# A change to a kernel

A Trainium2 kernel in raw Bass. Each change is traced through the code before it is run; then its result is given, and at the end why.

## The inputs

From the reference program:

~~~python
kernel_name = 'mk_xattn_ffn_d4_seqx_r8_2a48ef'
~~~

The reference program's inputs, by name, type and shape:

~~~text
x: float32 [4, 512, 128]
ctx_1024: float32 [4, 77, 128]
mask_Bx1xSxS2_bk1: bool [4, 1, 512, 77]
mask_BxS2_ik0: int32 [4, 77]
mask_1x1xSxS2_bk0: bool [1, 1, 512, 77]
L0_xattn_Wq: float32 [128, 128]
L0_xattn_bq: float32 [128]
L0_xattn_Wk: float32 [128, 128]
L0_xattn_bk: float32 [128]
L0_xattn_Wv: float32 [128, 128]
L0_xattn_bv: float32 [128]
L0_xattn_Wo: float32 [128, 128]
L0_xattn_bo: float32 [128]
L0_ffn_ln_gamma: float32 [128]
L0_ffn_ln_beta: float32 [128]
L0_ffn_gate_w: float32 [8, 128]
L0_ffn_w1: float32 [8, 256, 128]
L0_ffn_w2: float32 [8, 128, 256]
L1_xattn_q_w: float32 [128, 128]
L1_xattn_q_b: float32 [128]
L1_xattn_k_w: float32 [128, 128]
L1_xattn_k_b: float32 [128]
L1_xattn_v_w: float32 [128, 128]
L1_xattn_v_b: float32 [128]
L1_ffn_Wg: float32 [8, 128, 512]
L1_ffn_Wu: float32 [8, 128, 512]
L1_ffn_Wd: float32 [8, 512, 128]
L2_xattn_Wq: float32 [128, 128]
L2_xattn_Wk: float32 [128, 128]
L2_xattn_Wv: float32 [128, 128]
L2_xattn_Wo: float32 [128, 128]
L2_ffn_w1_shared: float32 [128, 512]
L2_ffn_w2_shared: float32 [512, 128]
L2_ffn_w1_routed: float32 [8, 128, 512]
L2_ffn_w2_routed: float32 [8, 512, 128]
L2_ffn_w_router: float32 [128, 8]
L3_xattn_gamma_media: float32 [128]
L3_xattn_beta_media: float32 [128]
L3_xattn_gamma_lat: float32 [128]
L3_xattn_beta_lat: float32 [128]
L3_xattn_Wq: float32 [128, 1024]
L3_xattn_bq: float32 [1024]
L3_xattn_Wkv: float32 [128, 2048]
L3_xattn_bkv: float32 [2048]
L3_xattn_Wo: float32 [1024, 128]
L3_xattn_bo: float32 [128]
L3_ffn_gate_w: float32 [128, 8]
L3_ffn_w1: float32 [8, 128, 512]
L3_ffn_w3: float32 [8, 128, 512]
L3_ffn_w2: float32 [8, 512, 128]
~~~

## The kernel

This version passes the check below. Parts that the changes do not touch are left out, as marked.

~~~python
import concourse.bass as bass
from concourse import mybir
from contextlib import ExitStack
PHASES = 8
B, S, D = 4, 512, 128
KC = 77
P = 128
NT = B * S // P
TB = 4
NB = NT // TB
EPS = 1e-5
NE = 8
H, HD = 16, 8
HG = 4
NG = H // HG
GW = HG * KC
NCH = 3
CH = -(-GW // NCH)
GWP = NCH * CH
VC = HD + 1
NEG = -1e30
LH, LD = 8, 128
KEYS = S + KC
KP = KC + 1
KW = S + KP
# ... lines 26 to 32 stand in the diff
          f0, f1, f2, f3, xw, xcols, out):
    f32, f32r, bf16 = mybir.dt.float32, mybir.dt.float32r, mybir.dt.bfloat16
    i32, u8 = mybir.dt.int32, mybir.dt.uint8
    ALU = mybir.AluOpType
    ACT = mybir.ActivationFunctionType
    AX = mybir.AxisListType
    ds = bass.ds
    stack = ExitStack()
    with stack:
        def sb(name, shape, dt=f32):
            return stack.enter_context(nc.sbuf_tensor(name, shape, dt))
        def sem(name):
            return stack.enter_context(nc.semaphore(name))
        psum = stack.enter_context(nc.psum_tensor("psum", [P, 8 * 512], f32))
        def bank(n, width=512):
            return psum[:, n * 512:n * 512 + width]
        x = sb("x", [P, NT, D])
        xh = sb("xh", [P, NB * KW], f32r)
        xl = sb("xl", [P, NB * KW], f32r)
# ... lines 52 to 58 stand in the diff
        nhv = sb("nhv", [P, NT])
        seed = sb("seed", [P, NT], i32)
        rstd = sb("rstd", [P, NT])
        rtmp = sb("rtmp", [P, NT])
        rstd2 = sb("rstd2", [P, NT])
        ctxT = sb("ctxT", [P, B * KC])
        aw = sb("aw", [P, 11 * P])
        wqh = sb("wqh", [P, 3 * P], f32r)
# ... lines 67 to 89 stand in the diff
        m1f = shared[:, 1024:1024 + B * KC].rearrange("p (b k) -> p b k", k=KC)
        m2u = shared[:, 1536:1536 + TB * KC // 4].bitcast(u8).rearrange("p (t k) -> p t k", k=KC)
        shifted = [shared[:, s * NG * GW:(s + 1) * NG * GW].rearrange("p (g k) -> p g k", g=NG)
# ... lines 93 to 109 stand in the diff
        combs = [shared[:, s * NT * P:(s + 1) * NT * P] for s in range(3)]
        gw = sb("gw", [P, 3, NE])
        gwg = sb("gwg", [P, NE])
# ... lines 113 to 130 left out
        xwT = shared[:, 4096:4096 + 3 * 512]
        crow = wraw[0:KC, 2048:2048 + B * D].rearrange("k (b d) -> k b d", b=B)
# ... lines 133 to 140 stand in the diff
        xprob = [shared[:, s * KW:s * KW + KEYS] for s in range(XS)]
        wsum = sb("wsum", [P, NT])
        comb = sb("comb", [P, NT, NE])
        combT = shared[0:NE, 0:NT * P]
        one_rows = sb("one_rows", [NT, P])
        comb_dram = [nc.dram_tensor(f"comb_dram{n}", [NE + 1, NT * P], f32, kind="Internal").ap() for n in range(3)]
        x_loaded, ctx_loaded, small_loaded = sem("x_loaded"), sem("ctx_loaded"), sem("small_loaded")
# ... lines 148 to 151 left out
        xn_ready, xT_ps, xh_done, xl_done = sem("xn_ready"), sem("xT_ps"), sem("xh_done"), sem("xl_done")
        x_done = sem("x_done")
        k_ps, k_free, kh_done, kl_done = sem("k_ps"), sem("k_free"), sem("kh_done"), sem("kl_done")
# ... lines 155 to 161 stand in the diff
        o_used, ont_ready, ot_done, out_ready, x_upd = (
            sem("o_used"), sem("ont_ready"), sem("ot_done"), sem("out_ready"), sem("x_upd"))
# ... lines 164 to 178 left out
        stats_done = sem("stats_done")
# ... lines 180 to 183 left out
            def link(self, ins):
                self.n += 1
                ins.then_inc(self.sem, 1)
                self.eng.wait_ge(self.sem, self.base + self.n)
            def enter(self, i, each):
                self.outer, self.each = self.base + self.n, each
                self.base, self.n = i * each + self.outer, 0
            def leave(self, times):
                assert self.n == self.each, (self.n, self.each)
                self.base, self.n = self.outer + times * self.each, 0
# ... lines 194 to 250 left out
        split_before = {item: sum(it[0] != "y" for it in in_order[:j]) for j, item in enumerate(in_order)}
        def score_tile(n):
            return 4 * (n // 5) + n % 5 if n < SLOTS and n % 5 < 4 else None
        def key_cols(b, t):
# ... lines 255 to 260 stand in the diff
            return ap.broadcast_to([n if d == at else size for d, size in enumerate(ap.shape)])
        @block.sync
        def _(sp):
            sp.dma_start(ctxT[:], ctx_t).then_inc(ctx_loaded, 16)
# ... lines 265 to 271 stand in the diff
            sp.dma_start(x[:], x_in.rearrange("b (t p) d -> p (b t) d", p=P)).then_inc(x_loaded, 16)
            sp.dma_start(gw[:], gates.rearrange("p (n e) -> p n e", n=3)).then_inc(late_loaded, 16)
            sp.dma_start(xc[:], xcols).then_inc(late_loaded, 16)
            sp.dma_start(crow, ctx_rows.rearrange("b k d -> k b d")).then_inc(late_loaded, 16)
# ... lines 276 to 282 stand in the diff
                if routed:
                    sp.wait_ge(consts, 1)
                    sp.dma_start(comb_dram[f.route][NE, :].rearrange("(a n) -> a n", n=P), one_rows[:]
                                 ).then_inc(comb_stored, 16)
                if f.index > 1:
                    sp.wait_ge(x_done, weights_free(f))
                else:
                    sp.wait_ge(cols_ps, 1)
                with sp.Fori(0, f.iters) as i:
                    for s in range(f.U):
                        sp.wait_ge(f.split, i * f.U + (s + 1))
# ... lines 294 to 298 left out
                    for s in range(f.U if routed else 0):
                        sp.wait_ge(f.y_used, i * f.NS + (s + 1) * NB)
                        sp.dma_start(combs[s],
                                     comb_dram[f.route][ds(i * f.U + s, 1), :].broadcast_to([P, NT * P])).then_inc(f.cb_in[s], 16)
            sp.wait_ge(x_done, len(phases))
            sp.dma_start(out.rearrange("b (t p) d -> p (b t) d", p=P), x[:]).then_inc(out_stored, 16)
            sp.wait_ge(out_stored, 16)
        @block.gpsimd
        def _(pool):
            st = Steps(pool, pool_step)
            g = nc.gpsimd
            g.memset(ident[:], 0.0)
# ... lines 311 to 330 stand in the diff
            st.link(g.affine_select(out=spread, in_=spread, compare_op=ALU.not_equal, fill=1.0, base=0,
                                    pattern=[[0, HG], [-1, KC]], channel_multiplier=1))
            for j in range(NCH):
                g.affine_select(out=cmask[:, j], in_=cmask[:, j], compare_op=ALU.is_ge, fill=0.0,
                                base=KC - 1 - CH * j, pattern=[[0, NG], [KC, HG]], channel_multiplier=-1)
            st.link(g.affine_select(out=tri[:], in_=tri[:], compare_op=ALU.is_ge, fill=0.0, base=-1,
                                    pattern=[[1, NE], [-1, NE]], channel_multiplier=0))
# ... lines 338 to 341 left out
            def clear_yacc(n):
                pool.wait_ge(xT_ps, NB * (n + 1))
                pool.sem_inc(pool_turn, 1)
                g.memset(yacc, 0.0).then_inc(yacc_zero, 1)
# ... lines 346 to 362 stand in the diff
                        pool.wait_ge(x_rec, m + 1)
                        g.tensor_scalar(xprob[m % XS], xprob[m % XS], xrd[:, z], 1.0, ALU.mult, ALU.mult
                                        ).then_inc(x_norm, 1)
                else:
                    for s in range(f.U):
                        pool.sem_inc(f.split, 1)
# ... lines 369 to 384 left out
        def _(act):
# ... lines 386 to 407 left out
            for n, (kind, f) in enumerate(phases):
# ... lines 409 to 418 left out
                if kind == "wide":
# ... lines 420 to 434 left out
                    def softmax(m):
                        u = m // 4
                        act.wait_ge(xs_max, m + 1)
                        if u >= 2:
                            act.wait_ge(xt_ready, 5 * (u - 1))
                        z = slice(m % XS, m % XS + 1)
                        o = 2 * (m % 2) * 512 + 512 - K0
                        a.activation(xprob[m % XS], psum[:, o:o + KEYS], ACT.Exp,
                                     bias=xnm[:, z], accum_out=xsum[:, z]).then_inc(x_exp, 1)
# ... lines 444 to 450 left out
                    def result(b):
# ... lines 452 to 454 left out
                        a.activation(act_out[b % 2][:], bank(7), ACT.Identity, bias=ycol[:]).then_inc(xo_done, 1)
                    for item in first_items:
                        high(item)
                    for n in range(SLOTS + ATTEND + 2):
# ... lines 459 to 462 left out
                        for item in slot_items[n]:
                            high(item)
                        if n >= ATTEND and (n - ATTEND) % (5 * LH) == 5 * LH - 1:
# ... lines 466 to 499 stand in the diff
                        a.activation(lexp[:], lsub[:], ACT.Exp).then_inc(lexp_ready, 1)
                        for b in range(NB):
# ... lines 502 to 508 left out
                    if f.gated:
                        act.sem_inc(f.g_used, 2)
                    with act.Fori(0, f.iters) as i:
# ... lines 512 to 519 left out
                        def high(k):
                            if f.gated:
                                act.wait_ge(f.hf_done, i * f.NK + (k + 3))
                            else:
                                act.wait_ge(f.g_used, i * f.NK + (k + 1))
                            act.wait_ge(f.h_used, i * f.NK + (f.NK + k - 3))
                            a.activation(hh[k % 4], h_bank(f, k), ACT.Copy).then_inc(f.hh_done, 1)
# ... lines 527 to 532 left out
        def _(dve):
# ... lines 534 to 538 left out
            for l, c in enumerate((0, 2, None)):
# ... lines 540 to 549 left out
                v.tensor_tensor(vall[:, l, :].rearrange("k (b d) -> k b d", b=B),
                                bank(1)[0:KC, :].rearrange("k (b d) -> k b d", b=B),
                                bcast(prows[0:KC, l, :], B, 1), ALU.add).then_inc(v_done, 1)
                dve.wait_ge(kh_done, l + 1)
                v.tensor_tensor(kl[:, l, :], kf, kh[:, l, :].bitcast(f32), ALU.subtract).then_inc(kl_done, 1)
            dve.wait_ge(wq_hi, 1)
            for l, c in enumerate((0, 4, 7)):
                ins = v.tensor_tensor(wql[:, l * P:(l + 1) * P], aw[:, c * P:(c + 1) * P],
# ... lines 558 to 571 stand in the diff
            dve.wait_ge(late_loaded, 48)
            st.link(v.tensor_scalar(gwg[:], gw[:, 0, :], pcols[:, 4:5], None, ALU.mult))
# ... lines 574 to 578 left out
            v.tensor_scalar(betaB[:], betaB[:], pcols[:, 5:6], None, ALU.mult).then_inc(gate_done, 1)
# ... lines 580 to 624 left out
            for n, (kind, f) in enumerate(phases):
# ... lines 626 to 663 left out
                    if b + 2 < NB:
                        normalise(b + 2)
# ... lines 666 to 672 stand in the diff
                            hi, lw = ((ah, al), (bh, bl))[j]
                            v.scalar_tensor_tensor(lw[:, c], bank(4 + 2 * r + j), 1.0 if j else LD ** -0.5,
# ... lines 675 to 749 stand in the diff
                        what, k, t = item
                        if what == "y":
                            dve.wait_ge(yT_ps, NB * FF[7] + k + 1)
                            xb = x[:, k * TB:(k + 1) * TB, :]
# ... lines 754 to 756 left out
                            dve.sem_inc(pj_lo, 1)
# ... lines 758 to 831 left out
                        def low(k):
                            if f.gated:
                                dve.wait_ge(f.g_used, i * f.NK + (k + 3))
                                dve.wait_ge(f.u_ready, i * f.NK + (k + 1))
                                v.tensor_tensor(h_bank(f, k), act_out[k % 2][:], h_bank(f, k), ALU.mult
                                                ).then_inc(f.hf_done, 1)
# ... lines 838 to 869 left out
        def _(pe):
            mm = nc.tensor.matmul
            def mm3(dst, lh, ll, rh, rl, start=True, stop=True):
                mm(dst, ll, rh, start=start, stop=False)
                mm(dst, lh, rl, start=False, stop=False)
                return mm(dst, lh, rh, start=False, stop=stop)
# ... lines 876 to 929 left out
            for n, (kind, f) in enumerate(phases):
                for b in range(NB):
                    pe.wait_ge(xn_ready, NB * n + b + 1)
                    for t in range(TB):
                        ins = nc.tensor.transpose(bank(b)[:, t * P:(t + 1) * P], xn[:, b * TB + t, :], ident[:])
                    ins.then_inc(xT_ps, 1)
# ... lines 936 to 1027 stand in the diff
                    def project(item):
                        what, k, t = item
                        j = place[item]
# ... lines 1031 to 1049 left out
                    def scores(m):
                        u, qt = m // 4, m % 4
                        b = u // LH
                        if qt == 0:
                            pe.wait_ge(pj_lo, place[("q", u, 0)] + 1)
                        if m >= 2:
                            pe.wait_ge(x_exp, m - 1)
                        q = slice(qt * P, (qt + 1) * P)
                        o = 2 * (m % 2)
                        for dst, c in ((bank(o)[:, 512 - K0:512], slice(b * KW, b * KW + K0)),
                                       (bank(o + 1, KW - K0), slice(b * KW + K0, (b + 1) * KW))):
                            ins = mm3(dst, wqx[u % 3][:, q], wqxl[u % 3][:, q], xh[:, c], xl[:, c])
                        ins.then_inc(xs_ready, 1)
                    def turn(k):
                        u, j = k // 5, k % 5
                        if j == 0:
                            pe.wait_ge(x_norm, 4 * u + 4)
                        if k >= 2:
                            pe.wait_ge(xt_lo, k - 1)
                        r = key_rows(j)
                        for qt in range(4):
                            ins = nc.tensor.transpose(
                                bank(5 + k % 2)[r, qt * P:(qt + 1) * P],
                                xprob[(4 * u + qt) % XS][:, j * P:j * P + r.stop], ident[:])
                        ins.then_inc(xt_ready, 1)
# ... lines 1075 to 1214 left out
~~~

## The check

Each version is built for the chip and then run in the instruction-level simulator with its race detector on. The run must end, and the outputs must be finite and agree with the reference within bounds. A version can fail by a data race, a semaphore race, a deadlock, NaN or inf, wrong values, a read of memory that it has not written, or a refusal by the build. The simulator fills memory that was never written with NaN and refuses most reads of bytes that still belong to an earlier tile.

## Change 1, to the kernel above

~~~diff
--- before.py
+++ after.py
@@ -26,7 +26,7 @@
 K0 = 296
 NU = LH * NB
 XS = 8
-CREDIT = 4096
+KS = 96
 class Experts:
     pass
 def build(nc, x_in, ctx_t, ctx_rows, mask0, mask1, mask2, attn_w, cols, rows, gates,
@@ -52,7 +52,6 @@
         xn = sb("xn", [P, NT, D])
         ident = sb("ident", [P, P])
         identb = sb("identb", [P, P], bf16)
-        ones_row = sb("ones_row", [1, P])
         stats = sb("stats", [P, NT, 6])
         mv = sb("mv", [P, NT, 2])
         vpe = sb("vpe", [P, NT])
@@ -67,23 +66,21 @@
         wql = sb("wql", [P, 3 * P], f32r)
         pcols = sb("pcols", [P, 8])
         prows = sb("prows", [P, 3, D])
-        worow = sb("worow", [1, D])
-        kh = sb("kh", [P, 3, B * KC], f32r)
-        kl = sb("kl", [P, 3, B * KC], f32r)
+        bo = sb("bo", [P, D])
+        k3 = sb("k3", [P, 3 * NG * B * KC], f32r)
         vall = sb("vall", [KC, 3, B * D])
-        hmask = sb("hmask", [P, H])
+        hm32 = sb("hm32", [KS, HG])
         cmask = sb("cmask", [CH, NCH, NG, HG])
         spreadp = sb("spreadp", [KC, GWP])
         spread = spreadp[:, 0:GW].rearrange("k (h c) -> k h c", h=HG)
         kb = sb("kb", [P, 10 * S], f32r)
-        kbh = [kb[:, s * H * KC:(s + 1) * H * KC] for s in range(2)]
-        kbl = [kb[:, (2 + s) * H * KC:(3 + s) * H * KC] for s in range(2)]
+        kst = kb[0:KS, 0:B * NG * GW].rearrange("r (b g h k) -> r b g h k", b=B, g=NG, h=HG)
         vx = [sb(f"vx{s}", [CH, NCH, H, VC]) for s in range(2)]
-        qh = [sb(f"qh{s}", [P, S], f32r) for s in range(2)]
-        ql = [sb(f"ql{s}", [P, S], f32r) for s in range(2)]
-        maskneg = sb("maskneg", [P, 3, NT, KC], bf16)
+        qh = sb("qh", [P, S], f32r)
+        ql = sb("ql", [P, S], f32r)
+        maskneg = sb("maskneg", [P, NT + 2 * TB, KC], bf16)
         seen = sb("seen", [P, B])
-        smax = sb("smax", [P, 2, HG])
+        smax = sb("smax", [P, 2, 2 * HG])
         shared = sb("shared", [P, 3 * NT * P])
         m0u = shared[:, 0:NT * KC // 4].bitcast(u8).rearrange("p (t k) -> p t k", k=KC)
         m1i = shared[:, 512:512 + B * KC].bitcast(i32).rearrange("p (b k) -> p b k", k=KC)
@@ -93,17 +90,18 @@
                    for s in range(2)]
         probs = [shared[:, 2 * NG * GW + s * NG * GWP:2 * NG * GW + (s + 1) * NG * GWP]
                  .rearrange("p (g k) -> p g k", g=NG) for s in range(2)]
-        pT = [sb(f"pT{s}", [CH, NCH * P]) for s in range(2)]
+        act_out = [sb(f"act_out{s}", [P, 512]) for s in range(2)]
+        pT = [sb(f"pT{s}", [CH, NCH * P])[:, :] for s in range(2)] + [act_out[s][0:CH, 0:NCH * P] for s in range(2)]
         rden = sb("rden", [P, H])
         onorm = [sb(f"onorm{s}", [P, H, HD]) for s in range(2)]
         wraw = sb("wraw", [P, 3072])
         kf = wraw[:, 2560:2560 + B * KC]
         wh = sb("wh", [P, 3072], f32r)
         wl = sb("wl", [P, 3072], f32r)
-        act_out = [sb(f"act_out{s}", [P, 512]) for s in range(2)]
-        qf = act_out[0][:, :]
-        oT = sb("oT", [P, P])[:, :]
+        oT = [act_out[s][:, 384:512] for s in range(2)]
+        kh, kl = wh[:, 0:3 * B * KC].rearrange("p (l k) -> p l k", l=3), wl[:, 0:3 * B * KC].rearrange("p (l k) -> p l k", l=3)
         hhl = sb("hhl", [P, 8 * 512], f32r)
+        qst = [hhl[0:KS, s * NG * S:(s + 1) * NG * S].rearrange("r (g q) -> r g q", g=NG) for s in range(2)]
         hh = [hhl[:, s * 512:(s + 1) * 512] for s in range(4)]
         hl = [hhl[:, (4 + s) * 512:(5 + s) * 512] for s in range(4)]
         yacc = xn[:, :, :].rearrange("p t d -> p (t d)")
@@ -133,8 +131,8 @@
         med = sb("med", [P, B * KC])
         xg = [shared[:, XS * KW + s * 512:XS * KW + (s + 1) * 512] for s in range(2)]
         vo = [[wh[:, 0:5 * 512], wl[:, 0:5 * 512]], [kb[:, 0:5 * 512], kb[:, 5 * 512:10 * 512]]]
-        wqx = [qh[0][:], qh[1][:], kh[:, :, :].rearrange("p l k -> p (l k)")[:, 0:S]]
-        wqxl = [ql[0][:], ql[1][:], kl[:, :, :].rearrange("p l k -> p (l k)")[:, 0:S]]
+        wqx = [qh[:, :], k3[:, 0:S], k3[:, S:2 * S]]
+        wqxl = [ql[:, :], k3[:, 2 * S:3 * S], k3[:, 3 * S:4 * S]]
         xsum = sb("xsum", [P, XS])
         xnm = sb("xnm", [P, XS])
         xrd = sb("xrd", [P, XS])
@@ -155,7 +153,8 @@
         v_ps, v_done = sem("v_ps"), sem("v_done")
         wq_hi, wq_lo = sem("wq_hi"), sem("wq_lo")
         mask_done = sem("mask_done")
-        q_ps, q_evac, qh_done, q_ready = sem("q_ps"), sem("q_evac"), sem("qh_done"), sem("q_ready")
+        q_ps, qh_done, q_ready, qst_in = sem("q_ps"), sem("qh_done"), sem("q_ready"), [sem(f"qst_in{s}") for s in range(2)]
+        k3_in, bo_added = [sem(f"k3_in{l}") for l in range(3)], sem("bo_added")
         vx_ps, vx_ready, kb_ready = sem("vx_ps"), sem("vx_ready"), sem("kb_ready")
         s_ready, s_used, p_ready = sem("s_ready"), sem("s_used"), sem("p_ready")
         pt_ready, pt_done, pv_done = sem("pt_ready"), sem("pt_done"), sem("pv_done")
@@ -255,6 +254,20 @@
             return slice(b * KW + t * P, b * KW + (t + 1) * P) if t < 4 else slice(b * KW + S, b * KW + S + KC)
         def key_rows(t):
             return slice(0, P if t < 4 else KC)
+        NSTEP = 2 * NT
+        DRAIN = 10
+        def prep_after(n):
+            return n // 8 + 1 if n % 8 == 1 and n // 8 + 1 < B else None
+        ring = {("q", 0): 0}
+        for n in range(NSTEP):
+            ring[("s", n)] = len(ring)
+            if prep_after(n) is not None:
+                ring[("q", prep_after(n))] = len(ring)
+        in_ring = {r: item for item, r in ring.items()}
+        def queries_stacked(eng, nth):
+            eng.wait_ge(qst_in[nth % 2], 16 * 12 * (nth // 2 + 1))
+        def mask_of(l, t):
+            return t if l == 0 else NT + t // TB if l == 1 else NT + TB + t % TB
         block = stack.enter_context(nc.Block())
         def bcast(ap, n, at):
             ap = ap.unsqueeze(at)
@@ -265,7 +278,7 @@
             sp.dma_start(aw[:], attn_w).then_inc(ctx_loaded, 16)
             sp.dma_start(pcols[:], cols).then_inc(small_loaded, 16)
             sp.dma_start(prows[:, 0:2, :], bcast(rows[0:2, :], P, 0)).then_inc(small_loaded, 16)
-            sp.dma_start(worow[:], rows[2:3, :]).then_inc(small_loaded, 16)
+            sp.dma_start(bo[:], rows[2:3, :].broadcast_to([P, D])).then_inc(small_loaded, 16)
             sp.dma_start(m0u, mask0.rearrange("b o (t p) k -> p (b o t) k", p=P)).then_inc(mask_loaded, 16)
             sp.dma_start(m1i, bcast(mask1, P, 0)).then_inc(mask_loaded, 16)
             sp.dma_start(m2u, mask2.rearrange("b o (t p) k -> p (b o t) k", p=P)).then_inc(mask_loaded, 16)
@@ -276,7 +289,25 @@
             for r in range(2):
                 sp.dma_start(xwraw[r].rearrange("p (e n) -> p e n", e=4),
                              xw[r * 4:(r + 1) * 4, :, :].rearrange("e p n -> p e n")).then_inc(xw_in[r], 16)
+            for l in range(3):
+                sp.wait_ge(kl_done, l + 1)
+                for j, src in enumerate((kh, kh, kl)):
+                    for g in range(NG):
+                        c = (l * NG + g) * B * KC
+                        sp.dma_start(k3[32 * j:32 * (j + 1), c:c + B * KC].bitcast(f32),
+                                     src[32 * g:32 * (g + 1), l, :].bitcast(f32)).then_inc(k3_in[l], 16)
+            def stack_queries(l):
+                for b in range(B):
+                    sp.wait_ge(q_ready, B * l + b + 1)
+                    if b >= 2:
+                        sp.wait_ge(s_ready, NSTEP * l + 8 * (b - 1))
+                    for j, src in enumerate((qh, ql, qh)):
+                        for g in range(NG):
+                            sp.dma_start(qst[b % 2][32 * j:32 * (j + 1), g, :].bitcast(f32),
+                                         src[32 * g:32 * (g + 1), :].bitcast(f32)).then_inc(qst_in[b % 2], 16)
             for kind, f in phases:
+                if kind == "attn":
+                    stack_queries(f)
                 if kind != "ffn":
                     continue
                 routed = f.route is not None
@@ -311,20 +342,22 @@
             g.memset(identb[:], 0.0)
             for w in (xh, xl):
                 g.memset(w[:, NT * P:].bitcast(f32), 0.0)
-            g.memset(ones_row[:], 1.0)
             g.memset(one_rows[:], 1.0)
-            g.memset(hmask[:], 1.0)
+            g.memset(hm32[:], 1.0)
             g.memset(cmask[:], 1.0)
             g.memset(spreadp[:], 0.0)
             g.memset(prows[:, 2, :], 0.0)
             st.link(g.memset(tri[:], 1.0))
             for m in (ident, identb):
-                g.affine_select(out=m[:], in_=m[:], compare_op=ALU.not_equal, fill=1.0, base=0,
-                                pattern=[[-1, P]], channel_multiplier=1)
-            st.link(g.affine_select(out=hmask[:], in_=hmask[:], compare_op=ALU.is_ge, fill=0.0, base=0,
-                                    pattern=[[-HD, H]], channel_multiplier=1))
-            g.affine_select(out=hmask[:], in_=hmask[:], compare_op=ALU.is_ge, fill=0.0, base=HD - 1,
-                            pattern=[[HD, H]], channel_multiplier=-1)
+                ins = g.affine_select(out=m[:], in_=m[:], compare_op=ALU.not_equal, fill=1.0, base=0,
+                                      pattern=[[-1, P]], channel_multiplier=1)
+            st.link(ins)
+            for j in range(3):
+                hm = hm32[32 * j:32 * (j + 1), :]
+                st.link(g.affine_select(out=hm, in_=hm, compare_op=ALU.is_ge, fill=0.0, base=0,
+                                        pattern=[[-HD, HG]], channel_multiplier=1))
+                st.link(g.affine_select(out=hm, in_=hm, compare_op=ALU.is_ge, fill=0.0, base=HD - 1,
+                                        pattern=[[HD, HG]], channel_multiplier=-1))
             for j in range(NCH):
                 g.affine_select(out=cmask[:, j], in_=cmask[:, j], compare_op=ALU.is_ge, fill=0.0,
                                 base=CH * j, pattern=[[0, NG], [-KC, HG]], channel_multiplier=1)
@@ -346,17 +379,19 @@
             for n, (kind, f) in enumerate(phases):
                 if kind == "attn":
                     l = f
-                    pool.wait_ge(kl_done, l + 1)
-                    with pool.Fori(0, 2) as i:
-                        for s in range(2):
-                            it = i + 2 * l
-                            pool.wait_ge(s_ready, it * 32 + (CREDIT + 16 * (s + 1) - 32))
-                            for src, dst in ((kh, kbh), (kl, kbl)):
-                                ins = g.tensor_tensor(
-                                    out=dst[s].rearrange("p (h k) -> p h k", h=H),
-                                    in0=bcast(src[:, l, ds(i * 2 * KC + s * KC, KC)].bitcast(f32), H, 1),
-                                    in1=bcast(hmask[:], KC, 2), op=ALU.mult)
-                            ins.then_inc(kb_ready, 1)
+                    pool.wait_ge(k3_in[l], 16 * 12)
+                    if l:
+                        pool.wait_ge(s_ready, NSTEP * l)
+                    for b in range(B):
+                        k = k3[0:KS, l * NG * B * KC:(l + 1) * NG * B * KC].bitcast(f32).rearrange(
+                            "r (g b k) -> r g b k", g=NG, b=B)[:, :, b, :]
+                        g.tensor_tensor(out=kst[:, b], in0=bcast(k, HG, 2), in1=bcast(bcast(hm32[:], NG, 1), KC, 3),
+                                        op=ALU.mult).then_inc(kb_ready, 1)
+                    if l == 0:
+                        for b in range(B):
+                            pool.wait_ge(xn_ready, b + 1)
+                            xb = x[:, b * TB:(b + 1) * TB, :]
+                            g.tensor_tensor(out=xb, in0=xb, in1=bcast(bo[:], TB, 1), op=ALU.add).then_inc(bo_added, 1)
                 elif kind == "wide":
                     for m in range(4 * NU):
                         z = slice(m % XS, m % XS + 1)
@@ -466,34 +501,43 @@
                             result((n - ATTEND) // (5 * LH))
                 if kind == "attn":
                     l, lo = f, (0 if f == 0 else 1)
-                    with act.Fori(0, 2) as i:
-                        it, io = i + 2 * l, i + 2 * lo
-                        def prep(s):
-                            act.wait_ge(q_evac, it * 2 + (s + 1))
-                            a.activation(qh[s][:], qf, ACT.Copy).then_inc(qh_done, 1)
-                        def copy_pT(n):
-                            act.wait_ge(pt_ready, it * 32 + (n + 1))
-                            if n >= 2:
-                                act.wait_ge(pv_done, it * 32 + (n - 1))
-                            a.activation(pT[n % 2][:], bank(2 + n % 2, NCH * P)[0:CH, :], ACT.Copy
-                                         ).then_inc(pt_done, 1)
-                        def copy_oT(t):
-                            act.wait_ge(ont_ready, io * 8 + (t + 1))
-                            a.activation(oT, bank(6)[:, 0:P], ACT.Copy).then_inc(ot_done, 1)
-                        prep(0)
-                        for t in range(8 + 2):
-                            if t == 2:
-                                prep(1)
-                            for gr in range(NG):
-                                if 1 <= t < 9:
-                                    copy_pT(4 * (t - 1) + gr)
-                                if gr == 1 and t >= 2 and l != 1:
-                                    copy_oT(t - 2)
-                            if t < 8:
-                                act.wait_ge(s_used, it * 32 + (CREDIT + 4 * t + 4))
-                                a.activation(probs[t % 2][:, :, 0:GW], shifted[t % 2][:], ACT.Exp
-                                             ).then_inc(p_ready, 1)
-                        act.wait_ge(x_upd, it * 8 + 8)
+                    def high(b):
+                        act.wait_ge(q_ps, B * l + b + 1)
+                        if b or l:
+                            queries_stacked(act, B * l + b - 1)
+                        o = 2 * (ring[("q", b)] % 2)
+                        if l < 2:
+                            ins = a.activation(qh[:], bank(o), ACT.Identity, bias=pcols[:, 2 * l:2 * l + 1])
+                        else:
+                            ins = a.activation(qh[:], bank(o), ACT.Copy)
+                        ins.then_inc(qh_done, 1)
+                    def softmax(n):
+                        act.wait_ge(s_used, NSTEP * l + n + 1)
+                        if n >= 4:
+                            act.wait_ge(pt_ready, 2 * (NSTEP * l + n - 3))
+                        t, g = n // 2, slice(2 * (n % 2), 2 * (n % 2) + 2)
+                        a.activation(probs[t % 2][:, g, 0:GW], shifted[t % 2][:, g, :], ACT.Exp).then_inc(p_ready, 1)
+                    def copy_pT(k):
+                        act.wait_ge(pt_ready, 2 * NSTEP * l + k + 1)
+                        if k >= 4:
+                            act.wait_ge(pv_done, 2 * NSTEP * l + k - 3)
+                        a.activation(pT[k % 4], bank(4 + k % 2, NCH * P)[0:CH, :], ACT.Copy).then_inc(pt_done, 1)
+                    def copy_oT(t):
+                        act.wait_ge(ont_ready, NT * lo + t + 1)
+                        if t >= 2:
+                            act.wait_ge(out_ready, NT * lo + t - 1)
+                        a.activation(oT[t % 2], bank(7)[:, 0:P], ACT.Copy).then_inc(ot_done, 1)
+                    high(0)
+                    for n in range(NSTEP + DRAIN):
+                        if 1 <= n <= NSTEP:
+                            softmax(n - 1)
+                        if 0 <= n - 2 < NSTEP:
+                            copy_pT(2 * (n - 2))
+                            copy_pT(2 * (n - 2) + 1)
+                        if n % 2 and 0 <= (n - 5) // 2 < NT and l != 1:
+                            copy_oT((n - 5) // 2)
+                        if n < NSTEP and prep_after(n) is not None:
+                            high(prep_after(n))
                 if kind == "ffn":
                     if f.route is not None:
                         act.wait_ge(lsub_ready, f.route + 1)
@@ -558,14 +602,11 @@
                                       wqh[:, l * P:(l + 1) * P].bitcast(f32), ALU.subtract)
             ins.then_inc(wq_lo, 1)
             dve.wait_ge(mask_loaded, 48)
-            v.tensor_scalar(maskneg[:, 0], m0u, NEG, None, ALU.mult)
+            v.tensor_scalar(maskneg[:, 0:NT], m0u, NEG, None, ALU.mult)
             st.link(v.tensor_scalar(m1f, m1i, 0.0, None, ALU.is_gt))
             v.tensor_reduce(seen[:], m1f, AX.X, ALU.min)
-            for b in range(B):
-                v.tensor_scalar(maskneg[:, 1, b * TB:(b + 1) * TB], bcast(m1f[:, b], TB, 1), NEG, None, ALU.mult)
-            for b in range(B):
-                ins = v.tensor_scalar(maskneg[:, 2, b * TB:(b + 1) * TB], m2u, -NEG, NEG, ALU.mult, ALU.add)
-            st.link(ins)
+            v.tensor_scalar(maskneg[:, NT:NT + TB], m1f, NEG, None, ALU.mult)
+            st.link(v.tensor_scalar(maskneg[:, NT + TB:NT + 2 * TB], m2u, -NEG, NEG, ALU.mult, ALU.add))
             st.link(v.tensor_scalar(seen[:], seen[:], -1.0, 1.0, ALU.mult, ALU.add))
             st.link(v.reciprocal(rden[:, 0:B], seen[:]))
             v.tensor_tensor(seen[:], seen[:], rden[:, 0:B], ALU.mult).then_inc(mask_done, 1)
@@ -666,7 +707,6 @@
                 if kind == "attn":
                     l, lo = f, (0 if f == 0 else 1)
                     if l == 0:
-                        dve.sem_inc(s_used, CREDIT)
                         dve.wait_ge(ab_hi, 4)
                         for r, j in ((1, 1), (0, 0), (0, 1), (1, 0)):
                             c = slice(r * 512, (r + 1) * 512)
@@ -675,75 +715,73 @@
                                                    hi[:, c].bitcast(f32), ALU.mult, ALU.subtract).then_inc(ab_lo, 1)
                     for s in range(2):
                         st.link(v.memset(probs[s][:, :, GW:GWP], 0.0))
-                    per = 8 * (4 + 1) + (8 if l == 1 else 0)
-                    with dve.Fori(0, 2) as i:
-                        st.enter(i, per)
-                        it, io = i + 2 * l, i + 2 * lo
-                        def prep(s):
-                            dve.wait_ge(q_ps, it * 2 + (s + 1))
-                            if s:
-                                dve.wait_ge(q_ready, it * 2 + s)
-                            if l < 2:
-                                ins = v.tensor_scalar(qf, bank(7), pcols[:, 2 * l:2 * l + 1], None, ALU.add)
-                            else:
-                                ins = v.tensor_copy(qf, bank(7))
-                            ins.then_inc(q_evac, 1)
-                            dve.wait_ge(qh_done, it * 2 + (s + 1))
-                            v.tensor_tensor(ql[s][:], qf, qh[s][:].bitcast(f32), ALU.subtract).then_inc(q_ready, 1)
-                            dve.wait_ge(vx_ps, it * 2 + (s + 1))
-                            v.tensor_tensor(
-                                vx[s][:, :, :, 0:HD].rearrange("r j h d -> r (j h) d"),
-                                bank(7)[0:CH, 0:NCH * D].rearrange("r (n d) -> r n d", d=HD),
-                                bcast(cmask[:].rearrange("r j g h -> r (j g h)"), HD, 2),
-                                ALU.mult).then_inc(vx_ready, 1)
-                        def shift(n):
-                            dve.wait_ge(s_ready, it * 32 + (CREDIT + n + 1))
-                            s3 = bank(n % 2, GW).rearrange("p (h k) -> p h k", h=HG)
-                            st.link(v.tensor_reduce(smax[:, n % 2, :], s3, AX.X, ALU.max))
-                            v.tensor_tensor(shifted[(n // 4) % 2][:, n % 4, :].rearrange("p (h k) -> p h k", h=HG),
-                                            s3, bcast(smax[:, n % 2, :], KC, 2), ALU.subtract).then_inc(s_used, 1)
-                        def norm(t):
-                            dve.wait_ge(pv_done, it * 32 + (4 * t + 4))
-                            o3 = bank(4 + t % 2, H * VC).rearrange("p (h c) -> p h c", h=H)
-                            st.link(v.reciprocal(rden[:], o3[:, :, HD:VC].rearrange("p h c -> p (h c)")))
-                            if l == 1:
-                                st.link(v.tensor_scalar(rden[:], rden[:], seen[:, ds(2 * i + (t // 4), 1)], None, ALU.mult))
-                            if t >= 2 and l != 1:
-                                dve.wait_ge(ont_ready, io * 8 + (t - 1))
-                            ins = v.tensor_tensor(onorm[t % 2][:], o3[:, :, 0:HD], bcast(rden[:], HD, 2), ALU.mult)
-                            ins.then_inc(o_used, 1)
-                            if l == 1:
-                                dve.wait_ge(o_used, it * 8 + (t + 1))
-                                xt = x[:, ds(i * 8 + t, 1), :]
-                                v.tensor_tensor(xt, xt, onorm[t % 2][:].rearrange("p h d -> p (h d)").unsqueeze(1),
-                                                ALU.add).then_inc(x_upd, 1)
-                        def tile_stats(t):
-                            dve.wait_ge(x_upd, it * 8 + (t + 1))
-                            v.bn_stats(stats[:, ds(i * 8 + t, 1), :].rearrange("p t c -> p (t c)"),
-                                       x[:, ds(i * 8 + t, 1), :].rearrange("p t c -> p (t c)")).then_inc(stats_done, 1)
-                        def update(t):
-                            dve.wait_ge(out_ready, io * 8 + (t + 1))
-                            xt = x[:, ds(i * 8 + t, 1), :]
-                            v.tensor_tensor(xt, xt, bank(6)[:, P:2 * P].unsqueeze(1), ALU.add).then_inc(x_upd, 1)
-                        prep(0)
-                        for t in range(8 + (2 if l != 1 else 1)):
-                            if t == 2:
-                                prep(1)
-                            if t < 8:
-                                if t >= 2:
-                                    dve.wait_ge(p_ready, it * 8 + (t - 1))
-                                for gr in range(NG):
-                                    shift(4 * t + gr)
-                            if l == 1 and 2 <= t:
-                                tile_stats(t - 2)
-                            if 1 <= t < 9:
-                                norm(t - 1)
-                            if t >= 3 and l != 1:
-                                tile_stats(t - 3)
-                            if t >= 2 and l != 1:
-                                update(t - 2)
-                        tile_stats(7)
-                    st.leave(2)
+                    def low(b):
+                        o = 2 * (ring[("q", b)] % 2)
+                        dve.wait_ge(qh_done, B * l + b + 1)
+                        if l < 2:
+                            ins = v.scalar_tensor_tensor(ql[:], bank(o), pcols[:, 2 * l:2 * l + 1],
+                                                         qh[:].bitcast(f32), ALU.add, ALU.subtract)
+                        else:
+                            ins = v.tensor_tensor(ql[:], bank(o), qh[:].bitcast(f32), ALU.subtract)
+                        ins.then_inc(q_ready, 1)
+                        dve.wait_ge(vx_ps, B * l + b + 1)
+                        if b >= 2:
+                            dve.wait_ge(pv_done, 2 * NSTEP * l + 16 * (b - 1))
+                        v.tensor_tensor(
+                            vx[b % 2][:, :, :, 0:HD].rearrange("r j h d -> r (j h) d"),
+                            bank(o + 1)[0:CH, 0:NCH * D].rearrange("r (n d) -> r n d", d=HD),
+                            bcast(cmask[:].rearrange("r j g h -> r (j g h)"), HD, 2),
+                            ALU.mult).then_inc(vx_ready, 1)
+                    def shift(n):
+                        t, g = n // 2, slice(2 * (n % 2), 2 * (n % 2) + 2)
+                        o = 2 * (ring[("s", n)] % 2)
+                        dve.wait_ge(s_ready, NSTEP * l + n + 1)
+                        s4 = psum[:, o * 512:(o + 2) * 512].rearrange("p (g k) -> p g k", g=2)[:, :, 0:GW].rearrange(
+                            "p g (h k) -> p g h k", h=HG)
+                        top = smax[:, n % 2, :].rearrange("p (g h) -> p g h", g=2)
+                        st.link(v.tensor_reduce(top, s4, AX.X, ALU.max))
+                        if n >= 4:
+                            dve.wait_ge(p_ready, NSTEP * l + n - 3)
+                        v.tensor_tensor(shifted[t % 2][:, g, :].rearrange("p g (h k) -> p g h k", h=HG),
+                                        s4, bcast(top, KC, 3), ALU.subtract).then_inc(s_used, 1)
+                    def norm(t):
+                        dve.wait_ge(pv_done, 2 * NSTEP * l + 4 * t + 4)
+                        o3 = bank(6)[:, 0:H * VC].rearrange("p (h c) -> p h c", h=H)
+                        st.link(v.reciprocal(rden[:], o3[:, :, HD:VC].rearrange("p h c -> p (h c)")))
+                        if l == 1:
+                            st.link(v.tensor_scalar(rden[:], rden[:], seen[:, t // TB:t // TB + 1], None, ALU.mult))
+                        if t >= 2 and l != 1:
+                            dve.wait_ge(ont_ready, NT * lo + t - 1)
+                        v.tensor_tensor(onorm[t % 2][:], o3[:, :, 0:HD], bcast(rden[:], HD, 2), ALU.mult
+                                        ).then_inc(o_used, 1)
+                    def update(t):
+                        if l == 0 and t % TB == 0:
+                            dve.wait_ge(bo_added, t // TB + 1)
+                        if l == 1:
+                            dve.wait_ge(o_used, NT * l + t + 1)
+                            y = onorm[t % 2][:].rearrange("p h d -> p (h d)")
+                        else:
+                            dve.wait_ge(out_ready, NT * lo + t + 1)
+                            y = bank(7)[:, P:2 * P]
+                        v.tensor_tensor(x[:, t, :], x[:, t, :], y, ALU.add).then_inc(x_upd, 1)
+                    def tile_stats(t):
+                        dve.wait_ge(x_upd, NT * l + t + 1)
+                        v.bn_stats(stats[:, t, :], x[:, t, :]).then_inc(stats_done, 1)
+                    behind = 5 if l == 1 else 7
+                    low(0)
+                    for n in range(NSTEP + DRAIN):
+                        if n % 2 and 0 <= (n - behind) // 2 < NT and l != 1:
+                            update((n - behind) // 2)
+                        if n % 2 and 0 <= (n - 5) // 2 < NT:
+                            norm((n - 5) // 2)
+                        if n < NSTEP:
+                            shift(n)
+                            if prep_after(n) is not None:
+                                low(prep_after(n))
+                        if n % 2 and 0 <= (n - behind) // 2 < NT and l == 1:
+                            update((n - behind) // 2)
+                        if n % 2 and 0 <= (n - behind - 2) // 2 < NT:
+                            tile_stats((n - behind - 2) // 2)
                     dve.sem_inc(x_done, 1)
                 elif kind == "wide":
                     def low(item):
@@ -936,92 +974,91 @@
                 if kind == "attn":
                     l, lo = f, (0 if f == 0 else 1)
                     if l == 0:
-                        pe.sem_inc(s_ready, CREDIT)
                         pe.wait_ge(ab_lo, 4)
                         pe.wait_ge(wq_lo, 1)
                         pe.wait_ge(mask_done, 1)
                     pe.wait_ge(xl_done, NB * (n + 1))
-                    with pe.Fori(0, 2) as i:
-                        it, io = i + 2 * l, i + 2 * lo
-                        def prep(s):
-                            if s:
-                                pe.wait_ge(vx_ready, it * 2 + s)
-                            cur = ds(i * 1024 + s * 512, 512)
-                            w = slice(l * P, (l + 1) * P)
-                            mm3(bank(7), wqh[:, w], wql[:, w], xh[:, cur], xl[:, cur]).then_inc(q_ps, 1)
-                            pe.wait_ge(q_evac, it * 2 + (s + 1))
-                            for j in range(NCH):
-                                ins = mm(bank(7)[0:CH, j * D:(j + 1) * D], spreadp[:, j * CH:(j + 1) * CH],
-                                         vall[:, l, ds(i * 2 * D + s * D, D)], start=True, stop=True)
-                            ins.then_inc(vx_ps, 1)
-                        def scores(n):
-                            t, gr = n // 4, n % 4
-                            s, tq = t // 4, t % 4
-                            if tq == 0 and gr == 0:
-                                pe.wait_ge(q_ready, it * 2 + (s + 1))
-                                pe.wait_ge(kb_ready, it * 2 + (s + 1))
-                            pe.wait_ge(s_used, it * 32 + (CREDIT + n - 1))
-                            q = slice(tq * P, (tq + 1) * P)
-                            w = slice(gr * GW, (gr + 1) * GW)
-                            dst = bank(n % 2, GW)
-                            mm3(dst, qh[s][:, q], ql[s][:, q], kbh[s][:, w], kbl[s][:, w], stop=False)
-                            mm(dst.rearrange("p (h k) -> p h k", h=HG), identb[:],
-                               maskneg[:, l, ds(i * 8 + t, 1), :].broadcast_to([P, HG, KC]),
-                               start=False, stop=True).then_inc(s_ready, 1)
-                        def transp(n):
-                            t, gr = n // 4, n % 4
-                            if gr == 0:
-                                pe.wait_ge(p_ready, it * 8 + (t + 1))
-                            if n >= 2:
-                                pe.wait_ge(pt_done, it * 32 + (n - 1))
-                            for j in range(NCH):
-                                ins = nc.tensor.transpose(bank(2 + n % 2)[0:CH, j * P:(j + 1) * P],
-                                                          probs[t % 2][:, gr, j * CH:(j + 1) * CH], ident[:])
-                            ins.then_inc(pt_ready, 1)
-                        def values(n):
-                            t, gr = n // 4, n % 4
-                            if t % 4 == 0 and gr == 0:
-                                pe.wait_ge(vx_ready, it * 2 + (t // 4 + 1))
-                            if gr == 0 and t >= 2:
-                                pe.wait_ge(o_used, it * 8 + (t - 1))
-                            pe.wait_ge(pt_done, it * 32 + (n + 1))
-                            for j in range(NCH):
-                                ins = mm(bank(4 + t % 2)[:, gr * HG * VC:(gr + 1) * HG * VC],
-                                         pT[n % 2][:, j * P:(j + 1) * P],
-                                         vx[t // 4][:, j, gr * HG:(gr + 1) * HG, :].rearrange("r h c -> r (h c)"),
-                                         start=(j == 0), stop=(j == NCH - 1))
-                            ins.then_inc(pv_done, 1)
-                        def turn(t):
-                            pe.wait_ge(o_used, it * 8 + (t + 1))
-                            if t >= 1:
-                                pe.wait_ge(x_upd, it * 8 + t)
-                            nc.tensor.transpose(bank(6)[:, 0:P], onorm[t % 2][:].rearrange("p h d -> p (h d)"),
-                                                ident[:]).then_inc(ont_ready, 1)
-                        def project(t):
-                            pe.wait_ge(ot_done, io * 8 + (t + 1))
-                            wo = aw[:, (3 if l == 0 else 10) * P:(4 if l == 0 else 11) * P]
-                            ins = mm(bank(6)[:, P:2 * P], oT, wo, start=True, stop=(l != 0))
-                            if l == 0:
-                                ins = mm(bank(6)[:, P:2 * P], ones_row[:], worow[:], start=False, stop=True)
-                            ins.then_inc(out_ready, 1)
-                        prep(0)
-                        for t in range(8 + 2):
-                            if t == 2:
-                                prep(1)
-                            for gr in range(NG):
-                                if t < 8:
-                                    scores(4 * t + gr)
-                                if 1 <= t < 9:
-                                    transp(4 * (t - 1) + gr)
-                                    if gr:
-                                        values(4 * (t - 1) + gr - 1)
-                                if gr == 1 and t >= 2 and l != 1:
-                                    turn(t - 2)
-                            if 1 <= t < 9:
-                                values(4 * (t - 1) + 3)
-                            if t >= 2 and l != 1:
-                                project(t - 2)
-                        pe.wait_ge(x_upd, it * 8 + 8)
+                    def ring_bank(item):
+                        r = ring[item]
+                        if r >= 2:
+                            what, k = in_ring[r - 2]
+                            if what == "s":
+                                pe.wait_ge(s_used, NSTEP * l + k + 1)
+                            else:
+                                pe.wait_ge(vx_ready, B * l + k + 1)
+                        return 2 * (r % 2)
+                    def prep(b):
+                        o = ring_bank(("q", b))
+                        w, c = slice(l * P, (l + 1) * P), slice(b * S, (b + 1) * S)
+                        mm3(bank(o), wqh[:, w], wql[:, w], xh[:, c], xl[:, c]).then_inc(q_ps, 1)
+                        for j in range(NCH):
+                            ins = mm(bank(o + 1)[0:CH, j * D:(j + 1) * D], spreadp[:, j * CH:(j + 1) * CH],
+                                     vall[:, l, b * D:(b + 1) * D], start=True, stop=True)
+                        ins.then_inc(vx_ps, 1)
+                    def scores(n):
+                        t, b = n // 2, n // 8
+                        o = ring_bank(("s", n))
+                        if n % 8 == 0:
+                            queries_stacked(pe, B * l + b)
+                            pe.wait_ge(kb_ready, B * l + b + 1)
+                        for j in range(2):
+                            g = 2 * (n % 2) + j
+                            dst = bank(o + j, GW)
+                            mm(dst, qst[b % 2][:, g, t % TB * P:(t % TB + 1) * P],
+                               kst[:, b, g].rearrange("r h k -> r (h k)"), start=True, stop=False)
+                            ins = mm(dst.rearrange("p (h k) -> p h k", h=HG), identb[:],
+                                     bcast(maskneg[:, mask_of(l, t), :], HG, 1), start=False, stop=True)
+                        ins.then_inc(s_ready, 1)
+                    def turn(k):
+                        n, t, g = k // 2, k // 4, k % 4
+                        if k % 2 == 0:
+                            pe.wait_ge(p_ready, NSTEP * l + n + 1)
+                        if k >= 2:
+                            pe.wait_ge(pt_done, 2 * NSTEP * l + k - 1)
+                        for j in range(NCH):
+                            ins = nc.tensor.transpose(bank(4 + k % 2)[0:CH, j * P:(j + 1) * P],
+                                                      probs[t % 2][:, g, j * CH:(j + 1) * CH], ident[:])
+                        ins.then_inc(pt_ready, 1)
+                    def values(k):
+                        t, g, b = k // 4, k % 4, k // 16
+                        if k % 16 == 0:
+                            pe.wait_ge(vx_ready, B * l + b + 1)
+                        if g == 0 and t:
+                            pe.wait_ge(o_used, NT * l + t)
+                        pe.wait_ge(pt_done, 2 * NSTEP * l + k + 1)
+                        o = g * HG * VC
+                        for j in range(NCH):
+                            ins = mm(bank(6)[:, o:o + HG * VC], pT[k % 4][:, j * P:(j + 1) * P],
+                                     vx[b % 2][:, j, g * HG:(g + 1) * HG, :].rearrange("r h c -> r (h c)"),
+                                     start=(j == 0), stop=(j == NCH - 1))
+                        ins.then_inc(pv_done, 1)
+                    def turn_out(t):
+                        pe.wait_ge(o_used, NT * l + t + 1)
+                        if t:
+                            pe.wait_ge(x_upd, NT * l + t)
+                        nc.tensor.transpose(bank(7)[:, 0:P],
+                                            onorm[t % 2][:].rearrange("p h d -> p (h d)"), ident[:]).then_inc(ont_ready, 1)
+                    def project(t):
+                        pe.wait_ge(ot_done, NT * lo + t + 1)
+                        wo = aw[:, (3 if l == 0 else 10) * P:(4 if l == 0 else 11) * P]
+                        mm(bank(7)[:, P:2 * P], oT[t % 2], wo, start=True, stop=True).then_inc(out_ready, 1)
+                    prep(0)
+                    for n in range(NSTEP + DRAIN):
+                        if n < NSTEP:
+                            scores(n)
+                        if 0 <= n - 2 < NSTEP:
+                            turn(2 * (n - 2))
+                            turn(2 * (n - 2) + 1)
+                        if n % 2 and 0 <= (n - 5) // 2 < NT and l != 1:
+                            turn_out((n - 5) // 2)
+                        if 0 <= n - 3 < NSTEP:
+                            values(2 * (n - 3))
+                            values(2 * (n - 3) + 1)
+                        if n % 2 == 0 and 0 <= (n - 6) // 2 < NT and l != 1:
+                            project((n - 6) // 2)
+                        if n < NSTEP and prep_after(n) is not None:
+                            prep(prep_after(n))
+                    pe.wait_ge(x_upd, NT * (l + 1))
                 elif kind == "wide":
                     pe.wait_ge(xl_done, NB * (n + 1))
                     pe.wait_ge(med_lo, 1)
~~~

### Trace

1. Hunks in order.
- Constants: `CREDIT` out, `KS = 96` in.
- Buffers: `kh`/`kl` become views of `wh`/`wl`. New `k3`, `bo`, `hm32`, `kst` (in `kb`) and `qst` (in `hhl`). `qh`/`ql` become single. `oT` and `pT[2:4]` move into `act_out`. `maskneg` has 24 rows.
- Wide aliases: `wqx[1:3]` and `wqxl[1:3]` move to `k3`.
- Semaphores: `q_evac` out; `qst_in[2]`, `k3_in[3]`, `bo_added` in.
- Helpers: `ring`, `prep_after`, `queries_stacked`, `mask_of`.
- sync: `bo` load, 36 `k3` copies, `stack_queries`.
- gpsimd: `hm32` masks, `kst` products, bias added into `x`.
- ACT, DVE and PE attention become unrolled over 32 steps, using banks 0-3 (ring), 4/5 (pT), 6 (values) and 7 (output).

2. Shapes. GW = 308, CH = 103, GWP = 309. `kst` needs 4*4*308 = 4928 of 5120 columns. Each `qst` is 4*512 = 2048, and two fill the 4096 of `hhl`. `kh` takes 924 of 3072 columns. `pT[2:4]` uses columns 0:384 and `oT` 384:512, so they are disjoint. `k3` adds 14784 bytes while `kh`, `kl`, half of `qh`/`ql`, half of `maskneg` and the old `oT` leave, so the total shrinks.

3. Arithmetic. The rows are (qh, ql, qh) against (kh, kh, kl), giving qh·kh + ql·kh + qh·kl over 96 partitions. `hm32` keeps row r of each 32-row block for head h when 8h <= r <= 8h+7. Each group's 32 channels hold its four heads, so the mask agrees. `mask_of` gives t, 16 + t//4 and 20 + t%4, matching what DVE writes. The bias enters `x` once, for l = 0, as the removed `ones_row` matmul did.

4. Operands. The `kst` product has free dims g, h, k. `shift` also has three: PSUM strides 512, 77, 1 against `top` with k repeated. The Trainium skill's page on DVE scalar operands calls the tensor_tensor layout three 3-D patterns; taken as free dims, with the partition count separate, these fit. Each DVE instruction has at most one PSUM tensor input. Pool touches only SBUF.

5. Ring. The order is q0=0, s0=1, s1=2, q1=3, s2=4, ..., s9=11, q2=12, s10=13. PE issues `prep(1)` after `scores(1)`, as the ring says. Item r waits for r-2: s1 waits `vx_ready` 1, q1 waits `s_used` 1, s3 waits `vx_ready` 2. A bank pair is therefore rewritten only after both ACT and DVE have read it, since `low` waits `qh_done`.

6. Is there a deadlock at `low(2)`? DVE at n=9 waits `pv_done` >= 16, but `values(15)` is issued by PE at n=10. PE first needs `scores(10)`, which waits `s_used` 10, given by `shift(9)` before `low(2)`. `turn(16)` and `turn(17)` need `p_ready` 9 from `softmax(8)` and `pt_done` up to 16 from `copy_pT(15)`, both on ACT at n=9. `turn_out(2)` at n=9 needs `o_used` 3 and `x_upd` 2, both done by DVE before `shift(9)`. `values(14)` and `values(15)` then run, and DVE continues. `low(3)` at n=17 repeats this with 32.

7. Output tail. `norm(0)` is at n=5 and needs `values(3)` from PE n=4. `turn_out(0)` is n=5, `copy_oT(0)` n=5, `project(0)` n=6, `update(0)` n=7. For t=15, norm is n=35, project 36, update 37 and stats 39, all below 42. Bank 6 waits `o_used` t; bank 7 waits `x_upd` t.

8. Query DMAs. Each block raises its `qst_in` by 192. PE waits 192*(nth//2+1). Block 2 issues after `s_ready` 8, which PE reaches only past its own wait on block 0, so one semaphore never has two blocks open. ACT waits for block b-1 before rewriting `qh`; DVE rewrites `ql` after `qh_done`. Both sources are protected.

9. Bias. Pool waits `xn_ready` b+1 before adding `bo`, and DVE waits `bo_added` before the first update of each four tiles. The wait on `small_loaded` is in left-out lines; DVE's prologue reads `prows`, loaded on that semaphore, but the awaited count is unseen. No fault can be shown there.

10. `k3` and the new home of `kh`/`kl`. The copies read `src[32 * g:32 * (g + 1), l, :]`, now bytes of `wh` and `wl` columns 0:924, for l = 0, 1, 2. Their completions go to `k3_in[l]`. The only wait is pool's `pool.wait_ge(k3_in[l], 16 * 12)` at attention layer l. Before the change `kh` had its own bytes.

11. When are `wh`/`wl` next written? They hold split expert weights. `if f.index > 1: ... else: sp.wait_ge(cols_ps, 1)` indicates a feed-forward phase at index 1, after attention 0 alone. By then only `k3_in[0]` has been awaited. The 24 copies for layers 1 and 2 have been issued, but nothing waits for their completion before that phase overwrites the columns. `k3_in` is new, so unchanged left-out lines cannot wait on it.

12. Does issue order close it? The `wraw` loads are issued on SP after the copies, and the split follows a load's semaphore. That orders issue, not completion: the Trainium skill's DMA page says completion is not FIFO per issuing engine and that the author's ordering is the completion semaphore. The same page says a semaphore increment lands after earlier writes of that SDMA engine, and 32-partition copies spread over 16 engines, so silicon would probably deliver good data through the later `qst_in` waits. A detector working from each DMA's own semaphore has no edge between those reads and the split's writes. Whether it credits the queue is not settled by the code.

13. Other aliases. `hhl` receives `qst` after `q_ready`, which follows PE's new projection and hence its older matmuls. `kst` waits `s_ready` 32*l. `k3` is rewritten in the wide phase after layer 2 is consumed.

14. Weighing. Schedule, values and banks hold. The one unclosed access is the layer 1 and 2 copy out of `wh`/`wl` against the first weight split. It would be reported as a data race with values otherwise right; if same-queue DMA order is credited, the version passes. The forecast is a data race, with moderate confidence.

Verdict before the run: it fails with a data race (chance of passing: 46 in 100).

### Result

The version passed the check. It also gave the right result on a Trainium2 chip.

## Why change 1 passed

A near version failed with a data race:

~~~text
RaceCondition: Serialization hazard (Pool instruction with Q7 core 2 reading SBUF partitions 32-47 then Pool instruction with Q7 core 0 reading SBUF partitions 32-47): the earlier instruction is Pool instruction #17 and engine Pool is only synchronized with Pool instructions through #14 when the current instruction issues; two Q7 cores both reading, or both writing, the same 16 SBUF partitions at the same time can corrupt data and hang the Pool engine (seen on trn2 hardware). Make the Pool engine wait for the earlier instruction's completion before it issues the current one.
Earlier instruction:
[cut]
~~~

From that version to this one (the hunks that bear on the fault; 14 others are left out):

~~~diff
--- before.py
+++ after.py
@@ -348,15 +350,13 @@
             st.link(g.memset(tri[:], 1.0))
             for m in (ident, identb):
-                g.affine_select(out=m[:], in_=m[:], compare_op=ALU.not_equal, fill=1.0, base=0,
-                                pattern=[[-1, P]], channel_multiplier=1)
-            for j in range(3):
-                hm = hm32[32 * j:32 * (j + 1), :]
-                ins = g.affine_select(out=hm, in_=hm, compare_op=ALU.is_ge, fill=0.0, base=0,
-                                      pattern=[[-HD, HG]], channel_multiplier=1)
+                ins = g.affine_select(out=m[:], in_=m[:], compare_op=ALU.not_equal, fill=1.0, base=0,
+                                      pattern=[[-1, P]], channel_multiplier=1)
             st.link(ins)
             for j in range(3):
                 hm = hm32[32 * j:32 * (j + 1), :]
-                g.affine_select(out=hm, in_=hm, compare_op=ALU.is_ge, fill=0.0, base=HD - 1,
-                                pattern=[[HD, HG]], channel_multiplier=-1)
+                st.link(g.affine_select(out=hm, in_=hm, compare_op=ALU.is_ge, fill=0.0, base=0,
+                                        pattern=[[-HD, HG]], channel_multiplier=1))
+                st.link(g.affine_select(out=hm, in_=hm, compare_op=ALU.is_ge, fill=0.0, base=HD - 1,
+                                        pattern=[[HD, HG]], channel_multiplier=-1))
             for j in range(NCH):
                 g.affine_select(out=cmask[:, j], in_=cmask[:, j], compare_op=ALU.is_ge, fill=0.0,
~~~

The place most open to breaking is the mask setup on Pool. `hm32[32 * j:32 * (j + 1), :]` starts at partition 0, 32 or 64, while `ident` and `identb` start at 0. Q7 cores count from the operand's start partition, so partitions 32-47 belong to core 2 for `identb` and to core 0 for the `hm32` block at j = 1. The message gives the rule: two cores reading, or both writing, the same 16 partitions need the earlier instruction's completion first. The hazard is real on trn2.

The near version issued both identity selects and three `hm32` selects in a row, with one `st.link(ins)` after all of them. The message's pair, core 2 then core 0 on partitions 32-47, is likely the `identb` select against the j = 1 select. Its j = 0 select covers only partitions 0-31, so it cannot be the earlier one.

This version puts `st.link(ins)` straight after the identity loop and wraps each `hm32` select in its own `st.link`. `link` increments on completion and makes Pool wait, so no core mapping changes with work in flight. The `cmask` selects also follow such a wait. The later `kst` products start at partition 0 in every operand.

The trace in hindsight. No step visited the core mapping of the Pool selects. Step 3 checked only the mask's values, and step 4 only that "Pool touches only SBUF". The offsets 32 and 64 in `hm32[32 * j:32 * (j + 1), :]`, beside selects that start at 0, show where cores change partitions; the `st.link` calls close it.

The forecast went wrong in steps 11, 12 and 14. Step 11 assumed that with no wait on `k3_in[1]` and `k3_in[2]` nothing ordered the copies before `wh`/`wl` are rewritten. The query copies come later on the same SP queue. Copies of both kinds have 32 partitions, so each uses all 16 engines. PE waits for their full count before layer 0's scores. The DMA page says each engine's increment lands after every earlier write from that engine, so the `k3` data has landed before the next phase. Step 12 quoted this rule, then set it aside for a guess about the detector. Its "not FIFO" citation concerns copies using different numbers of engines. The pass is consistent with this edge; how the checker models it is not printed.

To carry over. Before calling an unawaited copy a race, check whether a later awaited copy on the same queue uses every engine the first one used.
